# A change to a kernel

A Trainium2 kernel in raw Bass. Each change is traced through the code before it is run; then its result is given, and at the end why.

## The inputs

The reference program's inputs, by name, type and shape:

~~~text
x: float32 [32, 128, 128]
ctx_1024: float32 [32, 128, 128]
mask_Bx1xSxS2_ff0: float32 [32, 1, 128, 128]
mask_Bx1xSxS2_ik1: int32 [32, 1, 128, 128]
L0_xattn_wo_w: float32 [128, 128]
L0_xattn_wo_b: float32 [128]
L0_ffn_Wr: float32 [128, 8]
L0_ffn_br: float32 [8]
L0_ffn_W1: float32 [8, 128, 512]
L0_ffn_b1: float32 [8, 512]
L0_ffn_W2: float32 [8, 512, 128]
L0_ffn_b2: float32 [8, 128]
L1_xattn_wq: float32 [128, 128]
L1_xattn_wk: float32 [128, 128]
L1_xattn_wv: float32 [128, 128]
L1_xattn_wo: float32 [128, 128]
L1_xattn_bq: float32 [128]
L1_xattn_bk: float32 [128]
L1_xattn_bv: float32 [128]
L1_xattn_bo: float32 [128]
L1_ffn_clip_x: float32 [1]
L1_ffn_clip_down: float32 [1]
L1_ffn_w_gate: float32 [352, 128]
L1_ffn_w_up: float32 [352, 128]
L1_ffn_w_down: float32 [128, 352]
L2_xattn_Wq: float32 [128, 128]
L2_xattn_bq: float32 [128]
L2_xattn_Wk: float32 [128, 128]
L2_xattn_bk: float32 [128]
L2_xattn_Wv: float32 [128, 128]
L2_xattn_bv: float32 [128]
L2_xattn_Wo: float32 [128, 128]
L2_xattn_bo: float32 [128]
L2_ffn_slot_init: float32 [64, 128]
L2_ffn_slot_scale: float32 [64, 1]
L2_ffn_w1: float32 [64, 256]
L2_ffn_b1: float32 [64]
L2_ffn_w2: float32 [64, 64]
L2_ffn_b2: float32 [64]
L2_ffn_gru_wih: float32 [384, 128]
L2_ffn_gru_whh: float32 [384, 128]
L2_ffn_gru_bih: float32 [384]
L2_ffn_gru_bhh: float32 [384]
L2_ffn_wv: float32 [128, 128]
L2_ffn_bv: float32 [128]
L2_ffn_wo: float32 [128, 128]
L2_ffn_bo: float32 [128]
L2_ffn_tau: float32 [1]
L3_xattn_Wq: float32 [128, 1024]
L3_xattn_Wkv: float32 [128, 2048]
L3_xattn_Wout: float32 [1024, 128]
L3_xattn_bout: float32 [128]
L3_ffn_sw1: float32 [128, 256]
L3_ffn_sw2: float32 [128, 256]
L3_ffn_sw3: float32 [256, 128]
L3_ffn_ew1: float32 [8, 128, 256]
L3_ffn_ew2: float32 [8, 128, 256]
L3_ffn_ew3: float32 [8, 256, 128]
L3_ffn_rw: float32 [128, 8]
L3_ffn_rb: float32 [8]
~~~

## The kernel

This version passes the check below. Parts that the changes do not touch are left out, as marked.

~~~python
from contextlib import ExitStack
import concourse.bass as bass
import numpy as np
from concourse import mybir
F32 = mybir.dt.float32
BF16 = mybir.dt.bfloat16
F16 = mybir.dt.float16
I32 = mybir.dt.int32
ALU = mybir.AluOpType
ACT = mybir.ActivationFunctionType
AX = mybir.AxisListType.X
RMAX = bass.bass_isa.ReduceOp.max
P = 128
B, S, D = 32, 128, 128
# ... lines 15 to 17 left out
H = 16
DH = D // H
DH3 = 64
IC3 = H * DH3 // P
BLK = 8
NU = G * H // BLK
# ... lines 24 to 77 left out
def build(nc, x_d, ctx_d, ctxT_d, mask0_d, mask1_d, w_d, r_d, rank_d, we0_d, we3_d, big3_d, wg_d, wu_d, wd_d, out_d):
    with ExitStack() as stack:
# ... lines 80 to 118 left out
        va = sb("va", [P, G, H, DH + 1])
        pb = sb("pb", [P, 2, BLK * S])
        pt = sb("pt", [P, 2, BLK * S])
# ... lines 122 to 126 left out
        rc = sb("rc", [P, BLK])
        sums = sb("sums", [P, 2 * BLK])
        rcs = sb("rcs", [P, 2 * BLK])
        nm = sb("nm", [P, 2, BLK])
# ... lines 131 to 139 left out
        ps = stack.enter_context(nc.psum_tensor("ps", [P, 8, 512], F32))
# ... lines 141 to 146 left out
        def row_bcast(name, n):
            return R(name).unsqueeze(1).to_broadcast([P, n, R_AT[name][1]])
# ... lines 149 to 241 left out
        both_kinds = ["q_psum", "k_psum", "v_psum", "q_col", "k_col", "scores", "maxed", "exps", "transposed", "p_hi",
                      "p_lo", "pv", "o_recip", "normed", "oT_psum", "oT_ready", "out_psum", "bias_added"]
        att_a = attention_sems("a", both_kinds + ["q_ready", "masked", "o_read", "o_turned"])
# ... lines 245 to 252 left out
        slot = {name: isem(f"slot_{name}") for name in
                ["hid_psum", "hid", "logits", "logits_read", "shifted", "exps", "alpha", "in_psum", "in_ready", "wsum",
                 "xn_in", "gates_psum", "rz_in", "rz", "n_in", "n", "new", "newT_psum", "newT", "val_psum", "val",
                 "oT_psum", "oT", "out_psum", "out_read"]}
# ... lines 257 to 288 left out
        def router_dve(v, link, bias, sel, bank=7, n=1):
# ... lines 290 to 292 left out
            other = lg[:, :, :].unsqueeze(2).to_broadcast([P, G, E0, E0])
            own = lg[:, :, :].unsqueeze(3).to_broadcast([P, G, E0, E0])
# ... lines 295 to 299 left out
            link(v.tensor_tensor(cmp_b[:, :, :], cmp_b[:, :, :],
                                 W("below").unsqueeze(1).to_broadcast([P, G, E0 * E0]), ALU.mult))
            v.tensor_tensor(lg[:, :, :], lg[:, :, :], gs[:, 0:G].unsqueeze(2).to_broadcast([P, G, E0]),
# ... lines 303 to 307 left out
        def router_gates_dve(v, link, sel, gate, n=1):
# ... lines 309 to 311 left out
            link(v.reciprocal(gs[:, 2 * G:3 * G], gs[:, G:2 * G]))
            v.tensor_tensor(gate, gate, gs[:, 2 * G:3 * G].unsqueeze(2).to_broadcast([P, G, E0]),
# ... lines 314 to 332 left out
        def rank_pe(pe, sort, picked, bank, n_sel):
# ... lines 334 to 336 left out
            for b in range(n):
                m = pe.matmul(ps[:, bank, (b + 1) * E0:(n + 1) * E0].rearrange("p (b e) -> p b e", e=E0), ones[:, :],
                              picked[:, b:b + 1, :].to_broadcast([P, n - b, E0]), start=False, stop=(b == n - 1))
            m.then_inc(moe["rank"], 1)
        def rank_dve(v, link, sort, picked, bank, n):
# ... lines 342 to 350 left out
            link(v.tensor_tensor(filled, total.unsqueeze(2).to_broadcast([P, E0, nf]),
                                 sort.fills.unsqueeze(1).to_broadcast([P, E0, nf]), ALU.is_gt))
            link(v.tensor_reduce(n_tiles, filled, AX, ALU.add))
            link(v.tensor_tensor(product, n_tiles.unsqueeze(1).to_broadcast([P, E0, E0]),
                                 W("below").rearrange("p (e f) -> p e f", e=E0), ALU.mult))
            link(v.tensor_reduce(before, product, AX, ALU.add))
            link(v.scalar_tensor_tensor(pos, before.unsqueeze(1).to_broadcast([P, nb, E0]), float(P),
# ... lines 358 to 363 left out
        def rank_tiles_dve(v, link, sort):
# ... lines 365 to 369 left out
            link(v.tensor_tensor(compared, sort.iota.unsqueeze(2).to_broadcast([1, nt, E0]),
                                 after[0:1, :].unsqueeze(1).to_broadcast([1, nt, E0]), ALU.is_ge))
            link(v.tensor_reduce(n_before, compared, AX, ALU.add))
            v.tensor_scalar(sort.tile_e, n_before, float(E0 - 1), None, ALU.min).then_inc(moe["tiles"], 1)
        def rank_gates_dve(v, link, sort, gate):
# ... lines 375 to 380 left out
            link(v.tensor_tensor(is_later, pos, later.unsqueeze(2).to_broadcast([P, nb, E0]), ALU.is_equal))
# ... lines 382 to 386 left out
        with nc.Block() as block:
# ... lines 388 to 402 left out
            def _(g):
# ... lines 404 to 408 left out
                g.memset(h_all[:, 13:15, :].rearrange("p a t -> p (a t)")[:, 0:G * H * (DH + 1)]
                         .rearrange("p (n d) -> p n d", d=DH + 1)[:, :, DH:DH + 1], 1.0)
                g.memset(va[:, :, :, DH:DH + 1], 1.0).then_inc(setup_g, 1)
            @block.vector
            def _(v):
# ... lines 414 to 420 left out
                for t in range(7):
# ... lines 422 to 426 left out
                    link(v.reciprocal(sc[0:m, 2:3], scale))
# ... lines 428 to 446 left out
                v.reciprocal(sc[:, 5:6], sc[:, 4:5])
# ... lines 448 to 491 left out
        def mask0_add(v, out, scores, mask):
            return v.tensor_tensor(out, scores, mask.unsqueeze(1).to_broadcast([P, BLK, S]), ALU.add)
        def mask1_clip(v, out, scores, mask):
            return v.scalar_tensor_tensor(out, scores, -100.0, mask.unsqueeze(1).to_broadcast([P, BLK, S]),
                                          ALU.max, ALU.min)
        ORDER = [(layer, g) for layer in range(2) for g in range(NG)]
        NST = len(ORDER)
        NUN = NST * NU
# ... lines 500 to 511 left out
        for g in range(NP):
            for k, item in enumerate(order0):
# ... lines 514 to 516 left out
                tile_table[(TILE_PLACES[i], at, i)] = (g,) + item
        def tiles_at(place, n):
            return [tile_table[(place, n, i)] for i in range(len(TILE_PLACES)) if (place, n, i) in tile_table]
# ... lines 520 to 534 left out
        vas = [va, h_all[:, 13:15, :].rearrange("p a t -> p (a t)")[:, 0:G * H * (DH + 1)]
               .rearrange("p (b h d) -> p b h d", b=G, h=H)]
        os_ = [o, h_all[:, 16, :].rearrange("p (b d) -> p b d", b=G)]
# ... lines 538 to 550 left out
        with nc.Block() as block:
            @block.sync
            def _(sp):
                def loads(j):
                    layer, g = stream(j)
                    r = j % 2
                    if j >= 2:
                        sp.wait_ge(s["masked"], NU * (j - 1))
# ... lines 559 to 571 left out
                def load_weights(k):
                    g, t = divmod(k, NT0)
# ... lines 574 to 587 left out
                for n in range(NUN):
                    j, u = divmod(n, NU)
# ... lines 590 to 596 left out
                    for place in range(3):
                        for g, kind, t in tiles_at(place, n):
# ... lines 599 to 605 left out
                    if n == NUN - 1:
                        sp.wait_ge(s["scores"], NU * (NST - 1))
# ... lines 608 to 611 left out
            def _(pe):
# ... lines 613 to 648 left out
                def work(place, n):
                    j, u = divmod(n, NU)
# ... lines 651 to 671 left out
                    if layer is not None and here == (1, 6 if layer else 4):
                        pe.wait_ge(s["normed"], NU * j)
                        aux((s["oT_ready"], j))
                        for b in range(G):
                            m = pe.transpose(ps[:, 6, b * P:(b + 1) * P], os_[(j - 1) % 2][:, b, :], ident)
                        m.then_inc(s["oT_psum"], 1)
# ... lines 678 to 706 left out
                            m = pe.matmul(ps[:, 6, b * D:(b + 1) * D], gateT[:, b * S:(b + 1) * S], W("b2_0", E0),
                                          start=True, stop=True)
                        m.then_inc(moe["b2_psum"], 1)
                    if n == NUN + 2 and place == 0:
                        pe.wait_ge(loaded[0], so_far[0] + 16)
                        aux((s["k_col"], NG + 1))
                        pe.matmul(ps[:, 6, :], W("wk2"), keys[0][:, :], start=True, stop=True).then_inc(s["k_psum"], 1)
                    if n == NUN + 4 and place == 0:
                        aux((v_dve, NG + 1))
                        for b in range(G):
                            m = pe.matmul(ps[:, 6, b * D:(b + 1) * D], keys[0][:, b * S:(b + 1) * S], W("wv2"), start=True,
                                          stop=True)
                        m.then_inc(s["v_psum"], 1)
                    for item in tiles_at(place, n):
                        tile(*item)
                turn_y(front, 1, (front.yT_ready, 1))
                for n in range(NUN + 2 * NU):
                    if n < NUN:
                        j, u = divmod(n, NU)
                        layer, g = stream(j)
                        r = j % 2
                        b, c = divmod(u, 2)
                        if u == 0:
                            pe.wait_ge(s["q_ready"], j + 1)
                            if layer == 0:
                                pe.wait_ge(loaded[r], loaded_by[j])
                            else:
                                pe.wait_ge(s["k_col"], g + 1)
                        if n:
                            pe.wait_ge(s["masked"], n)
                        for k in range(BLK):
                            i, a = divmod(k, 2)
                            at = 32 * (2 * c + a)
                            m = pe.matmul(ps[:, a, i * S:(i + 1) * S], qms[r][at:at + 32, i, b * S:(b + 1) * S],
                                          keys[r][at:at + 32, b * S:(b + 1) * S], start=True, stop=True)
                        m.then_inc(s["scores"], 1)
                    work(0, n)
                    if 0 <= n - 1 < NUN:
                        p = n - 1
                        for k in range(BLK):
                            if k % 4 == 0:
                                if p:
                                    pe.wait_ge(s["p_lo" if k else "p_hi"], p)
                                if not k and not any(tiles_at(place, n) for place in range(3)):
                                    for i in range(IDLE_A):
                                        pe.matmul(ps[:, 2, i % 4 * P:(i % 4 + 1) * P], ident, ident, start=True, stop=True)
                                pe.wait_ge(s["exps"], 2 * p + 1 + k // 4)
                            m = pe.transpose(ps[:, 2 + k // 4, (k % 4) * S:(k % 4 + 1) * S],
                                             pb[:, p % 2, k * S:(k + 1) * S], ident)
                            if k % 4 == 3:
                                m.then_inc(s["transposed"], 1)
                    work(1, n)
                    if 0 <= n - 2 < NUN:
                        p = n - 2
                        j, u = divmod(p, NU)
                        layer, g = stream(j)
                        b, c = divmod(u, 2)
                        if u == 0:
                            pe.wait_ge(v_dve if layer else v_pool, g + 1)
                        if p:
                            pe.wait_ge(s["o_read"], p)
                        pe.wait_ge(s["p_hi"], p + 1)
                        pe.wait_ge(s["p_lo"], p + 1)
                        for k in range(BLK):
                            i, a = divmod(k, 4)
                            m = pe.matmul(ps[32 * a:32 * a + DH + 1, 4, i * S:(i + 1) * S],
                                          vas[j % 2][:, b, BLK * c + k, :], pt[:, p % 2, k * S:(k + 1) * S],
                                          start=True, stop=True)
# ... lines 775 to 780 stand in the diff
                    work(2, n)
            @block.scalar
            def _(a):
                def tile(g, kind, t):
                    k = NT0 * g + t
                    if kind == "turn":
                        first, end = quad(t, NT0)
                        a.wait_ge(moe["xT_psum"], NQ0 * g + t + 1)
                        if NQ0 * g + t >= 4:
                            of, at = divmod(NQ0 * g + t - 4, NQ0)
                            a.wait_ge(moe["hid_psum"], NT0 * of + quad(at, NT0)[1])
                        a.activation(xsT0[:, (NQ0 * g + t) % 4, 0:(end - first) * P], ps[:, 5, 0:(end - first) * P], ACT.Copy)\
                            .then_inc(moe["xT"], 1)
                    if kind == "hidden" and k % 2 == 0:
                        a.wait_ge(moe["hid_psum"], k + 1)
                        if k >= 4:
                            a.wait_ge(moe["expert"], k - 3)
                        for c in range(C0):
                            m = a.activation(hT[:, k % 4, c * P:(c + 1) * P], ps[:, 5, c * P:(c + 1) * P], ACT.Relu,
                                             bias=b1_0[:, k % NWS, c:c + 1])
                        m.then_inc(moe["hid_act"], 1)
                    if kind == "back":
                        first, end = quad(t, NT0)
                        a.wait_ge(moe["expert"], NT0 * g + end)
                        if NQ0 * g + t >= 3:
                            a.wait_ge(moe["stored"], 16 * (NQ0 * g + t - 2))
                        a.activation(ys0[:, (NQ0 * g + t) % 3, 0:end - first, :].rearrange("p t d -> p (t d)"), ps[:, 7, 0:(end - first) * D],
                                     ACT.Copy).then_inc(moe["turned_back"], 1)
                def work(place, n):
                    j, u = divmod(n, NU)
                    here = (place, u)
                    layer, g = stream(j + 1)
                    if layer == 0 and here == (2, 3):
                        a.wait_ge(front.yT_psum, g + 1)
                        a.wait_ge(s["q_ready"], j + 1)
                        a.activation(qT[:, :], ps[:, 6, :], ACT.Copy).then_inc(front.yT_ready, 1)
                    if layer == 1 and here == (1, 1):
                        a.wait_ge(s["k_psum"], g + 1)
                        a.activation(keys[(j + 1) % 2][:, :], ps[:, 6, :], ACT.Identity, bias=W("bk1"))\
                            .then_inc(s["k_col"], 1)
                    if layer == 1 and here == (1, 5):
                        a.wait_ge(late.yT_psum, g + 1)
                        a.activation(yT[:, :], ps[:, 6, :], ACT.Copy).then_inc(late.yT_ready, 1)
                    if layer == 1 and here == (1, 6):
                        a.wait_ge(s["q_psum"], g + 1)
                        a.wait_ge(s["q_ready"], j + 1)
                        a.activation(qT[:, :], ps[:, 6, :], ACT.Identity, bias=W("bq1")).then_inc(s["q_col"], 1)
                    layer, g = stream(j - 1)
                    if layer is not None and here == (0, 7 if layer else 5):
                        a.wait_ge(s["oT_psum"], j)
                        a.activation(oT[:, :], ps[:, 6, :], ACT.Copy).then_inc(s["oT_ready"], 1)
                    layer, g = stream(j - 2)
                    if layer == 0 and here == (0, 0):
                        a.wait_ge(experts.yT_psum, g + 1)
                        a.activation(yTm[:, :], ps[:, 6, :], ACT.Copy).then_inc(experts.yT_ready, 1)
                    if layer == 0 and here == (0, 1):
                        router_act(a, gates0[g % 2], g + 1)
                    if n == NUN + 2 and place == 1:
                        a.wait_ge(s["k_psum"], NG + 1)
                        a.wait_ge(s["scores"], NUN)
                        a.activation(kT[:, :], ps[:, 6, :], ACT.Identity, bias=W("bk2")).then_inc(s["k_col"], 1)
                    for item in tiles_at(place, n):
                        tile(*item)
# ... lines 844 to 856 stand in the diff
                        if p >= 2:
                            a.wait_ge(s["pv"], p - 1)
                        a.activation(pt[:, p % 2, 0:4 * S], ps[:, 2, :], ACT.Copy).then_inc(s["p_hi"], 1)
                        if not any(tiles_at(place, n) for place in range(3)):
                            a.wait_ge(s["transposed"], 2 * p + 2)
                            a.activation(pt[:, p % 2, 4 * S:8 * S], ps[:, 3, :], ACT.Copy).then_inc(s["p_lo"], 1)
                    work(1, n)
                    if n < NUN:
                        a.wait_ge(s["maxed"], n + 1)
                        for k in range(BLK):
                            m = a.activation(pb[:, n % 2, k * S:(k + 1) * S], pb[:, n % 2, k * S:(k + 1) * S], ACT.Exp,
                                             bias=nm[:, n % 2, k:k + 1])
                            if k % 4 == 3:
                                m.then_inc(s["exps"], 1)
                    work(2, n)
            @block.gpsimd
            def _(g_):
                def pow_(f, n):
                    layernorm_pool(g_, f, n)
                def values(j, g):
                    g_.wait_ge(loaded[j % 2], loaded_by[j])
                    if j >= 2:
                        g_.wait_ge(s["pv"], NU * (j - 1))
                    g_.tensor_copy(vas[j % 2][:, :, :, 0:DH].rearrange("p b h d -> p (b h) d"),
                                   ctx[:, :, :].rearrange("p b (h d) -> p (b h) d", h=H)).then_inc(v_pool, 1)
                pow_(front, 1)
                values(0, 0)
                for n in range(NUN + 2 * NU):
                    j, u = divmod(n, NU)
                    layer, g = stream(j + 1)
                    if layer == 1 and u == 0:
                        g_.wait_ge(moe["stored"], 16 * NQ0 * (g // 2 + 1))
                        if g:
                            g_.wait_ge(moe["gathered"], 16 * 2 * G * g)
                            g_.wait_ge(moe["combined"], g)
                        for k in range(2 * G):
                            e = k // G * PB + g % 2 * G + k % G
                            g_.indirect_dma_start(yg0[:, k, :], None, ys_d[g // 2],
                                                  bass.IndirectOffsetOnAxis(ap=sort0[g // 2].idx[:, e:e + 1], axis=0))\
                                .then_inc(moe["gathered"], 16)
                    if layer == 0 and u == 1:
                        pow_(front, g + 1)
                    if layer == 0 and u == 2:
                        values(j + 1, g)
                    if layer == 1 and u == 3:
                        pow_(late, g + 1)
                    if layer == 1 and u == 5:
                        g_.wait_ge(late.y_ready, g + 1)
                        g_.tensor_tensor(x_group(g), x_group(g), row_bcast("bo1", G), ALU.add).then_inc(s["bias_added"], 1)
                    layer, g = stream(j - 1)
                    if layer is not None and u == (7 if layer else 5):
                        pow_(last_ln if layer else experts, g + 1)
                    layer, g = stream(j - 2)
                    if layer == 0 and g % 2 and u >= 4:
                        p = g // 2
                        if u == 4:
                            g_.wait_ge(moe["index"], p + 1)
                            g_.wait_ge(xs_zeroed, 16 * NP)
                            if p:
                                g_.wait_ge(moe["scattered"], 16 * 2 * PB * p)
                        for k in range(4 * (u - 4), 4 * (u - 3)):
                            g_.indirect_dma_start(xs_d[p], bass.IndirectOffsetOnAxis(ap=sort0[p].idx[:, k:k + 1], axis=0),
                                                  expert_ys[(2 * p + k % PB // G) % 3][:, k % G, :], None).then_inc(moe["scattered"], 16)
                g_.wait_ge(moe["gathered"], 16 * 2 * G * NG)
                g_.wait_ge(moe["scattered"], 16 * 2 * G * NG)
            @block.vector
            def _(v):
# ... lines 924 to 930 left out
                def queries(j, there, heads_mask):
                    v.wait_ge(*there)
                    if j >= 2:
                        v.wait_ge(s["scores"], NU * (j - 1))
# ... lines 935 to 962 left out
                def work(place, n):
                    j, u = divmod(n, NU)
# ... lines 965 to 975 left out
                        v.wait_ge(loaded[(j + 1) % 2], loaded_by[j + 1])
                        link(v.tensor_scalar(mk, mk.bitcast(I32), 0.0, NEG, ALU.is_equal, ALU.mult))
                        v.tensor_scalar(mk, mk, 100.0, None, ALU.add).then_inc(mask_ready, 1)
                    if layer == 1 and here == (1, 3):
                        v.wait_ge(s["v_psum"], g + 1)
                        v.wait_ge(s["pv"], NU * j)
                        v.tensor_tensor(vas[(j + 1) % 2][:, :, :, 0:DH],
                                        ps[:, 6, :].rearrange("p (b h d) -> p b h d", b=G, h=H),
                                        R("bv1").rearrange("p (h d) -> p h d", h=H).unsqueeze(1)
                                        .to_broadcast([P, G, H, DH]), ALU.add).then_inc(v_dve, 1)
                    if layer == 1 and here == (3, 3):
                        combine(g)
                        stats(late, g, g + 1)
                    if layer == 1 and here == (3, 4):
                        v.wait_ge(late.yT_psum, g)
                        apply(late, g, g + 1)
                    if layer == 1 and here == (3, 6):
                        queries(j + 1, (s["q_col"], g + 1), W("hms"))
                    layer, g = stream(j - 1)
                    if layer == 0 and here == (3, 5):
                        v.wait_ge(s["out_psum"], j)
                        v.tensor_tensor(r0[:, :, :], tiles(6), row_bcast("wo_b0", G), ALU.add).then_inc(out_read, 1)
                        v.wait_ge(out_read, j)
                        v.scalar_tensor_tensor(x_group(g), r0[:, :, :], 0.0, x_group(g), ALU.max, ALU.add)\
                            .then_inc(x_kept, 1)
                        v.wait_ge(x_kept, g + 1)
                        stats(experts, g, g + 1)
                    if layer == 0 and here == (3, 6):
                        if g >= 3:
                            v.wait_ge(moe["scattered"], 16 * 2 * PB * ((g - 3) // 2 + 1))
                            v.wait_ge(experts.yT_psum, g - 2)
                        experts.y = expert_ys[g % 3]
                        apply(experts, g, g + 1)
                    if layer == 1 and here == (3, 7):
                        v.wait_ge(s["bias_added"], g + 1)
                        v.wait_ge(s["out_psum"], j)
                        v.tensor_tensor(x_group(g), tiles(6), x_group(g), ALU.add).then_inc(out_read, 1)
                        v.wait_ge(out_read, j)
                        stats(last_ln, g, g + 1)
                    layer, g = stream(j - 2)
                    if layer == 1 and here == (3, 0):
                        v.wait_ge(late.yT_psum, sum(kind for kind, _ in ORDER[:j + 1]))
                        apply(last_ln, g, g + 1)
                    if layer == 1 and here == (3, 1):
                        v.wait_ge(last_ln.y_ready, g + 1)
                        y3 = y[:, :, :].rearrange("p b d -> p (b d)")
                        v.tensor_copy(h_all[:, g * NC1, :], y3)
                        v.tensor_reduce(ymax[:, g:g + 1], y3, AX, ALU.max, apply_absolute_value=True)
                    layer, g = stream(j - 2)
                    if layer == 0 and here == (3, 0):
                        router_dve(v, link, "br0", picked0[g % 2], 6, g + 1)
                    if layer == 0 and here == (3, 2):
                        router_gates_dve(v, link, picked0[g % 2], gates0[g % 2], g + 1)
                        if g % 2:
                            rank_dve(v, link, sort0[g // 2], sel_z[:, 0:PB, :], 6, g // 2 + 1)
                            rank_tiles_dve(v, link, sort0[g // 2])
                            rank_gates_dve(v, link, sort0[g // 2], gates[:, :, :])
                    if layer == 0 and here == (1, 4):
                        v.wait_ge(moe["gateT_psum"], g + 1)
                        v.tensor_copy(gateT, ps[0:E0, 6, :]).then_inc(moe["gateT"], 1)
                    layer, g = stream(j - 3)
                    if layer == 0 and here == (3, 1):
                        v.wait_ge(moe["b2_psum"], g + 1)
                        v.tensor_tensor(x_group(g), tiles(6), x_group(g), ALU.add).then_inc(moe["b2_added"], 1)
                    if n == NUN + 4 and place == 1:
                        v.wait_ge(s["v_psum"], NG + 1)
                        v.wait_ge(s["pv"], NU * (NST - 1))
# ... lines 1043 to 1049 stand in the diff
                queries(0, (front.yT_ready, 1), W("hm"))
                for n in range(NUN + 2 * NU):
                    work(0, n)
                    if 0 <= n - 4 < NUN:
                        p = n - 4
                        j, u = divmod(p, NU)
                        b, c = divmod(u, 2)
                        turned = ps[:, 4, 2 * P:4 * P].rearrange("p (k d) -> p k d", d=32)
                        v.wait_ge(s["o_turned"], p + 1)
                        v.reciprocal(rc[:, :], turned[:, :, DH]).then_inc(s["o_recip"], 1)
                        v.wait_ge(s["o_recip"], p + 1)
                        if u == 0 and j >= 2:
                            v.wait_ge(s["oT_psum"], j - 1)
                        v.tensor_tensor(os_[j % 2][:, b, c * 64:(c + 1) * 64].rearrange("p (k d) -> p k d", d=DH),
                                        turned[:, :, 0:DH], rc[:, :].unsqueeze(2).to_broadcast([P, BLK, DH]), ALU.mult)\
                            .then_inc(s["normed"], 1)
                    if n < NUN:
                        j, u = divmod(n, NU)
                        layer, g = stream(j)
                        b = u // 2
                        if u == 0:
                            v.wait_ge(*((mask_ready, g + 1) if layer else (loaded[j % 2], loaded_by[j])))
                        v.wait_ge(s["scores"], n + 1)
                        if n >= 2:
                            v.wait_ge(s["transposed"], 2 * (n - 1))
                        buf = pb[:, n % 2, :].rearrange("p (j k) -> p j k", k=S)
                        (mask1_clip if layer else mask0_add)(v, buf, ps[:, 0:2, :].rearrange("p a (j k) -> p (a j) k", k=S),
                                                             masks[j % 2][:, b, :]).then_inc(s["masked"], 1)
                        v.wait_ge(s["masked"], n + 1)
                        if n >= 2:
                            v.wait_ge(s["exps"], 2 * (n - 1))
                        v.tensor_reduce(nm[:, n % 2, :], buf, AX, ALU.max, negate=True).then_inc(s["maxed"], 1)
                    work(1, n)
                    if 0 <= n - 1 < NUN and any(tiles_at(place, n) for place in range(3)):
                        p = n - 1
                        v.wait_ge(s["transposed"], 2 * p + 2)
                        if p >= 2:
                            v.wait_ge(s["pv"], p - 1)
                        v.tensor_copy(pt[:, p % 2, 4 * S:8 * S], ps[:, 3, :]).then_inc(s["p_lo"], 1)
                    work(2, n)
                    work(3, n)
        next_iteration()
        xq = [pt[:, 0, n * 256:(n + 1) * 256].bitcast(BF16) for n in range(2)]
        xqT = [pt[:, 1, n * 256:(n + 1) * 256].bitcast(BF16) for n in range(2)]
        FF_ORDER = list(range(1, NG)) + [0]
        IDLE_B = 3
        spread = hT[:, 7, 0:P]
        with nc.Block() as block:
            @block.sync
            def _(sp):
                sp.dma_start(big[:, 0:SLOTS3], big3_d).then_inc(large_loaded, 16)
                sp.dma_start(big[:, CONST3:INDEX3], rank_d).then_inc(large_loaded, 16)
                for j, g in enumerate(FF_ORDER):
                    if g:
                        sp.wait_ge(moe["hid_dve"], (j + 1) * NC1)
                        sp.dma_start(h_d[g][:, 0:NC1 - 1, :], h_all[:, g * NC1:g * NC1 + NC1 - 1, :]).then_inc(h_stored, 16)
                        sp.dma_start(h_d[g][0:CH1[-1][1], NC1 - 1, :], h_all[0:CH1[-1][1], g * NC1 + NC1 - 1, :])\
                            .then_inc(h_stored, 16)
                sp.wait_ge(large_loaded, 16 * (n_large + 2))
                sp.wait_ge(h_stored, 32 * (NG - 1))
            @block.tensor
            def _(pe):
                t_out = ps[:, 7, 0:256].bitcast(BF16)
                def spread_max(n):
                    pe.wait_ge(max_spread, n)
                    pe.transpose(ps[:, 6, 0:P], spread, ident).then_inc(max_turned, 1)
                def turn(j):
                    pe.wait_ge(front.y_ready, j + 1)
                    if j:
                        pe.wait_ge(front.yT_ready, j)
                    for b in range(G):
                        m = pe.transpose(t_out[:, b * P:(b + 1) * P], xq[j % 2][:, b * D:(b + 1) * D], identb[:, :])
                    m.then_inc(front.yT_psum, 1)
                def idle_work(count):
                    for k in range(count):
                        pe.matmul(ps[:, 7, 256 + k % 2 * P:256 + (k % 2 + 1) * P], ident, ident, start=True, stop=True)
                spread_max(1)
                idle_work(IDLE_B * NC1)
                turn(0)
                for j in range(NG):
                    pe.wait_ge(front.yT_ready, j + 1)
                    for c, (at, m) in enumerate(CH1):
                        if j:
                            pe.wait_ge(moe["silu"], (j - 1) * NC1 + c + 1)
                            pe.wait_ge(moe["hid_dve"], (j - 1) * NC1 + c + 1)
                        pe.matmul(ps[0:m, c, :], wgq[:, at:at + m], xqT[j % 2], start=True, stop=True)
                        pe.matmul(ps[0:m, 3 + c, :], wuq[:, at:at + m], xqT[j % 2], start=True, stop=True)\
                            .then_inc(moe["hid_psum"], 1)
                        idle_work(IDLE_B)
                    if j + 1 < NG:
                        turn(j + 1)
                spread_max(2)
            @block.scalar
            def _(a):
                def scaled(j):
                    source = h_all[:, FF_ORDER[j] * NC1, :]
                    a.activation(source, source, ACT.Identity, scale=sc[:, 11:12], bias=sc[:, 12:13]).then_inc(x_copied, 1)
                def rounded(j):
                    a.wait_ge(quantised, j + 1)
                    if j >= 2:
                        a.wait_ge(front.yT_psum, j - 1)
                    a.activation(xq[j % 2], h_all[:, FF_ORDER[j] * NC1, :], ACT.Identity, bias=sc[:, 13:14])\
                        .then_inc(front.y_ready, 1)
                def turned(j):
                    a.wait_ge(front.yT_psum, j + 1)
                    if j >= 2:
                        a.wait_ge(moe["hid_psum"], (j - 1) * NC1)
                    a.activation(xqT[j % 2], ps[:, 7, 0:256].bitcast(BF16), ACT.Copy).then_inc(front.yT_ready, 1)
                a.wait_ge(scales, 1)
                scaled(0)
                scaled(1)
                rounded(0)
                turned(0)
                a.wait_ge(scales, 2)
                for j in range(NG):
# ... lines 1165 to 1168 left out
                    for c, (at, m) in enumerate(CH1):
                        if c == NC1 - 1 and j + 1 < NG:
                            turned(j + 1)
# ... lines 1172 to 1178 left out
            def _(v):
                link = linker(v, steps)
                def spread_max(n, parts):
# ... lines 1182 to 1186 left out
                    v.reciprocal(sc[:, 11:12], sc[:, 10:11]).then_inc(scales, 1)
# ... lines 1188 to 1214 left out
        L2_AT = [[NU * g + u if g < FILL else NU * FILL + 2 * NU * (g - FILL) + 2 * u for u in range(NU)] for g in range(NG)]
# ... lines 1216 to 1220 left out
        units = sorted([(L2_AT[g][u], 2, g, u) for g in range(NG) for u in range(NU)] +
# ... lines 1222 to 1289 left out
        order = [(hs, place, item) for (hs, place) in sorted(pe_items) for item in pe_items[(hs, place)]]
        hidden_order = [item[0::2] for _, _, item in order if item[1] == "hidden"]
        assert hidden_order == [(g, i) for g in range(ND) for i in range(NTILE)]
        assert [item[0::2] for _, _, item in order if item[1] == "output"] == hidden_order
# ... lines 1294 to 1306 left out
        for hs, place, item in order:
            g, kind, i = item
            if kind in ("turn", "hidden"):
                bank = TAIL_BANKS[uses % len(TAIL_BANKS)] if hs >= TAIL else BANK_X
                uses += hs >= TAIL
                x_bank[item], x_before[item] = bank, x_last.get(bank)
# ... lines 1313 to 1331 left out
        vas = [va, slot512(0, 2)[:, 0:G * H * (DH + 1)].rearrange("p (b h d) -> p b h d", b=G, h=H)]
# ... lines 1333 to 1375 left out
        with nc.Block() as block:
            @block.sync
            def _(sp):
                def load_weights(k):
                    g, t = divmod(k, NT)
                    if g < ND and (t == 0 or k < NW3):
                        sp.wait_ge(moe["tiles"], g + 1)
                    if k >= NW3:
                        gb, tb = divmod(k - NW3, NT)
# ... lines 1385 to 1445 left out
            def _(pe):
# ... lines 1447 to 1498 left out
                def work(place, hs):
# ... lines 1500 to 1524 left out
                    for b in range(G):
                        g = find([at[b] for at in ROW_AT], hs)
                        if g is not None and place == 0:
                            pe.wait_ge(n2["o_read"], number[(2, g, 2 * b + 1)] + 1)
                            bank_a((n2["row_added"], G * g + b + 1))
                            for e in range(4):
                                c, i = divmod(e, 2)
# ... lines 1532 to 1594 left out
                    if g is not None and place == 0:
                        pe.wait_ge(slot["in_ready"], g + 1)
                        bank_b((slot["xn_in"], g + 1))
                        for b in range(G):
                            q, a = divmod(b, 2)
# ... lines 1600 to 1626 left out
                    if g is not None and place in (0, 2):
# ... lines 1628 to 1633 left out
                        m.then_inc(slot["oT_psum"], 1)
# ... lines 1635 to 1662 left out
                    for item in tile_items(place, hs):
                        tile(*item)
                def values(hs):
                    p = unit_at.get(hs - 2)
                    if p is not None:
# ... lines 1668 to 1672 left out
                        if layer == 2:
                            b, c = divmod(t, 2)
                            if t == 0 and g:
                                pe.wait_ge(v_dve, g)
                            for k in range(BLK):
                                i, a = divmod(k, 4)
                                m = pe.matmul(ps[32 * a:32 * a + DH, BANK_PV, i * S:(i + 1) * S],
                                              vas[g % 2][:, b, BLK * c + k, 0:DH], pt[:, p % 2, k * S:(k + 1) * S],
# ... lines 1681 to 1690 left out
                def scores(n):
# ... lines 1692 to 1695 left out
                    if layer == 2:
                        b, c = divmod(t, 2)
# ... lines 1698 to 1701 left out
                        for k in range(BLK):
                            i, a = divmod(k, 2)
# ... lines 1704 to 1715 left out
                def dense(kind, i):
                    if kind == "hidden":
                        e, c = divmod(i, 2)
# ... lines 1719 to 1747 left out
                for hs in range(FIRST, LAST + 1):
# ... lines 1749 to 1751 left out
                    work(0, hs)
                    p = unit_at.get(hs - 1)
                    for half in range(2):
# ... lines 1755 to 1764 left out
                        if half == 0:
                            values(hs)
                            work(1, hs)
                            if follows in alternating:
                                scores(follows)
                    work(2, hs)
# ... lines 1771 to 1774 left out
            def _(a):
# ... lines 1776 to 1803 left out
                def work(place, hs):
                    if place == 1:
                        for item in evacuations(place, hs):
                            tile(*item)
# ... lines 1808 to 1840 left out
                    if g and place == 2:
                        a.wait_ge(n2["k_psum"], g)
                        if g >= 2:
                            a.wait_ge(n2["scores"], number[(2, g - 2, NU - 1)] + 1)
# ... lines 1845 to 1871 left out
                    if g is not None and place in (1, 2):
                        half = place - 1
                        a.wait_ge(slot["oT_psum"], 2 * g + half + 1)
# ... lines 1875 to 1890 left out
                    if place == 2:
                        for item in evacuations(place, hs):
                            tile(*item)
                for hs in range(FIRST, LAST + 1):
                    n, p = unit_at.get(hs), unit_at.get(hs - 1)
                    for half in range(2):
# ... lines 1897 to 1906 left out
                        if half == 0:
# ... lines 1908 to 1912 left out
                            work(1, hs)
                    p = unit_at.get(hs - 2)
                    if p is not None:
                        _, layer, g, t = units[p]
                        a.wait_ge(n2["pv"], p + 1)
                        if layer == 2:
                            k = NU * g + t
# ... lines 1920 to 1929 left out
                    work(2, hs)
# ... lines 1931 to 1938 left out
            def _(g_):
# ... lines 1940 to 1944 left out
                def norm(n, half):
# ... lines 1946 to 1948 left out
                    g_.tensor_tensor(p4, p4, r4.unsqueeze(2).to_broadcast([P, 4, S]), ALU.mult).then_inc(n2["p_normed"], 1)
# ... lines 1950 to 2003 left out
            def _(v):
# ... lines 2005 to 2013 left out
                def quantise(g, n):
                    block, kind = divmod(n, 3)
# ... lines 2016 to 2059 left out
                def work(place, hs):
                    for item in hidden_rows(place, hs):
                        tile(*item)
# ... lines 2063 to 2106 left out
                    if g is not None and place == 1:
                        v.wait_ge(down_psum, g + 1)
                        v.tensor_tensor(r0[:, :, :], tiles(BANK_B), dscB[:, :].unsqueeze(1).to_broadcast([P, G, D]),
# ... lines 2110 to 2120 left out
                    if g and place == 1:
                        v.wait_ge(n2["v2_psum"], g)
                        if g >= 2:
                            v.wait_ge(n2["pv"], number[(2, g - 2, NU - 1)] + 1)
                        v.tensor_tensor(vas[g % 2][:, :, :, 0:DH],
                                        ps[:, BANK_B, :].rearrange("p (b h d) -> p b h d", b=G, h=H),
                                        R("bv2").rearrange("p (h d) -> p h d", h=H).unsqueeze(1)
                                        .to_broadcast([P, G, H, DH]), ALU.add).then_inc(v_dve, 1)
# ... lines 2129 to 2151 left out
                    if g is not None and place == 2:
# ... lines 2153 to 2156 left out
                        v.tensor_tensor(slg, slg, stop8[:, :, 0:1].to_broadcast([P, G, SLOTS]), ALU.subtract)\
                            .then_inc(slot["shifted"], 1)
                    g = slot_at(hs, 4)
                    if g is not None and place == 1:
# ... lines 2161 to 2163 left out
                        slink(v.reciprocal(srow[:, G:2 * G], srow[:, 0:G]))
                        v.tensor_tensor(alpha, alpha, srow[:, G:2 * G].unsqueeze(2).to_broadcast([P, G, SLOTS]),
                                        ALU.mult).then_inc(slot["alpha"], 1)
                    g = slot_at(hs, 5)
                    if g is not None and place == 1:
# ... lines 2169 to 2171 left out
                        slink(v.reciprocal(srow[:, 10:12], srow[:, 8:10]))
# ... lines 2173 to 2183 left out
                    if g is not None and place == 1:
                        v.wait_ge(slot["rz"], g + 1)
                        v.wait_ge(slot["xn_in"], g + 1)
                        slink(v.scalar_tensor_tensor(rz[:, :, 0:D], rz[:, :, 0:D], 1.0,
                                                     hn_c[:, :].unsqueeze(1).to_broadcast(both), ALU.add, ALU.mult))
# ... lines 2189 to 2195 left out
                    if g is not None and place == 2:
                        v.wait_ge(slot["val_psum"], g + 1)
                        if g:
                            v.wait_ge(slot["oT_psum"], 2 * g)
# ... lines 2200 to 2234 left out
                def dense(kind, i):
                    x = x_group(NG - 1)
                    if kind == "hidden":
                        e, c = divmod(i, 2)
# ... lines 2239 to 2258 left out
                def hs_rows():
                    return hs_c[:, :].unsqueeze(1).to_broadcast(both)
# ... lines 2261 to 2267 left out
                def sums_inv(n, half):
# ... lines 2269 to 2272 left out
                    v.reciprocal(rcs[:, at:at + 4], sums[:, at:at + 4]).then_inc(n2["sums_turned"], 1)
                for hs in range(FIRST, LAST + 1):
# ... lines 2275 to 2281 left out
                    work(1, hs)
# ... lines 2283 to 2289 left out
                    work(2, hs)
# ... lines 2291 to 2302 left out
def kernel(**inputs):
# ... lines 2304 to 2310 left out
    def head_rows(v):
        out = np.zeros((P, 4, D), np.float32)
        for block in range(4):
            for k in range(4):
                at = (4 * block + k) * DH
                out[32 * k:32 * k + DH, block, :] = v[at:at + DH, :]
        return out.reshape(P, 4 * D)
    h_of = np.arange(P) // DH % 4
    head = (h_of[:, None] == np.arange(4)[None, :]).astype(np.float32)
    below = np.tile((np.arange(E0)[None, :] < np.arange(E0)[:, None]).astype(np.float32).reshape(1, -1), (P, 1))
    parts = {
# ... lines 2322 to 2331 left out
        "rw3": a["L3_ffn_rw"], "hm": head, "hms": head * np.float32(DH ** -0.5),
# ... lines 2333 to 2367 left out
~~~

## The check

Each version is built for the chip and then run in the instruction-level simulator with its race detector on. The run must end, and the outputs must be finite and agree with the reference within bounds. A version can fail by a data race, a semaphore race, a deadlock, NaN or inf, wrong values, a read of memory that it has not written, or a refusal by the build. The simulator fills memory that was never written with NaN and refuses most reads of bytes that still belong to an earlier tile. The race detector takes semaphore waits and drains, with what follows from them, as order. Queue order serves between TensorE's matmuls and transposes, except in the row-tile case below; on another engine it does not order a compute instruction's write after an earlier compute instruction's read, whatever the distance. It also counts as data races, when nothing orders them, two engines on one PSUM bank and 32-partition quadrant, reads included; two matmuls from different row tiles of one tiling mode into one bank and quadrant; and two Pool instructions in which different Q7 cores both read or both write the same 16 partitions, the cores being counted from each operand's start partition. A wait on an engine's compute instruction covers its earlier compute instructions. Most reads of SBUF or PSUM bytes last written under another tensor's name are refused, padding included.

## Change 1, to the kernel above

~~~diff
--- before.py
+++ after.py
@@ -775,6 +775,8 @@
                         m.then_inc(s["pv"], 1)
                     if 0 <= n - 3 < NUN:
                         pe.wait_ge(s["o_read"], n - 2)
+                        if n - 3:
+                            pe.wait_ge(s["normed"], n - 3)
                         for i in range(2):
                             m = pe.transpose(ps[:, 4, (2 + i) * P:(3 + i) * P], ou[:, i * S:(i + 1) * S], ident)
                         m.then_inc(s["o_turned"], 1)
@@ -844,13 +846,13 @@
                 a.wait_ge(front.yT_psum, 1)
                 a.activation(qT[:, :], ps[:, 6, :], ACT.Copy).then_inc(front.yT_ready, 1)
                 for n in range(NUN + 2 * NU):
-                    work(0, n)
                     if 0 <= n - 3 < NUN:
                         p = n - 3
                         a.wait_ge(s["pv"], p + 1)
                         if p:
-                            a.wait_ge(s["normed"], p)
+                            a.wait_ge(s["o_turned"], p)
                         a.activation(ou[:, :], ps[:, 4, 0:2 * S], ACT.Copy).then_inc(s["o_read"], 1)
+                    work(0, n)
                     if 0 <= n - 1 < NUN:
                         p = n - 1
                         a.wait_ge(s["transposed"], 2 * p + 1)
@@ -1043,7 +1045,7 @@
                         v.tensor_tensor(va[:, :, :, 0:DH], ps[:, 6, :].rearrange("p (b h d) -> p b h d", b=G, h=H),
                                         R("bv2").rearrange("p (h d) -> p h d", h=H).unsqueeze(1)
                                         .to_broadcast([P, G, H, DH]), ALU.add).then_inc(v_dve, 1)
-                    for item in tiles_at(place, n):
+                    for item in tiles_at(place - 1, n) if place in (1, 2) else tiles_at(2, n - 1) if place == 0 else ():
                         tile(*item)
                 stats(front, 0, 1)
                 apply(front, 0, 1)
~~~

### Trace

1. Hunks in order.
   - PE, unit p = n-3: adds `pe.wait_ge(s["normed"], n - 3)` before the transposes of `ou` into bank 4, columns 256-511. It is skipped at n = 3.
   - ScalarE: the `ou` copy (bank 4, columns 0-255) moves ahead of `work(0, n)`. Its wait changes from `s["normed"], p` to `s["o_turned"], p`.
   - VectorE: expert tiles shift one slot later. Place 0 tiles run at place 1, place 1 tiles at place 2, and place 2 tiles of n-1 at place 0 of n.

2. Bank 4 users. PE pv writes columns 0-255 (`ps[32 * a:32 * a + DH + 1, 4, i * S:...]`). ScalarE reads 0-255 on all partitions. PE transposes write 256-511. VectorE reads 256-511 through `turned`, in `v.reciprocal` and the normalising `tensor_tensor`. All four share one 2 KiB bank and every quadrant. The Trainium skill's PSUM page says two different engines on one bank and quadrant collide even at disjoint columns, reads against reads included. Each pair of engines therefore needs an order.

3. New PE wait, values. At n = 3 there is none, and nothing has yet been normalised. At n = 4 it wants normed >= 1, which VectorE posts for unit 0 at its n = 4. At n = 20 it wants 17, posted for unit 16 at VectorE n = 20. At n = NUN+2 it wants NUN-1. Does it cycle? VectorE's norm at n waits `o_turned` >= n-3, posted by PE at n-1. That norm sits ahead of VectorE's mask of n, which needs scores n, issued earlier on PE in the same iteration. No cycle. This wait orders the overwrite of `turned` by the next transpose.

4. The `ou` buffer. ScalarE rewrites it for unit p after `o_turned` >= p, so PE has finished reading unit p-1. PE reads it after `o_read` >= n-2 = p+1. Both directions on `ou` stay closed.

5. ScalarE read against VectorE read of bank 4: does anything still order them? Take n = 4.
   - ScalarE, unit 1: waits pv >= 2 and o_turned >= 1, then reads bank 4.
   - VectorE, unit 0: waits o_turned >= 1, then reads bank 4 twice and posts normed = 1.
   - pv = 2 is posted by PE at n = 3, before o_turned = 1 on the same queue. One event thus releases both readers.
   - Formerly ScalarE waited normed >= 1, which put its read after VectorE's.

6. Could an indirect wait supply that order? ScalarE's queue before this copy ends with n = 3: transposed >= 5, possibly transposed >= 6, maxed >= 4. maxed = 4 comes from VectorE's n = 3 reduce, ahead of the n = 4 norm. PE's o_turned = 1 follows only work up to PE n = 3, where the new normed wait is skipped. In the other direction, VectorE's norm waits on o_turned and o_recip, neither of which follows ScalarE's unit 1 copy. No edge exists either way.

7. A middle trip, n = 20. ScalarE unit 17 waits pv >= 18 and o_turned >= 17. VectorE unit 16 waits o_turned >= 17. PE's wait at n = 19 covers normed >= 16, units 0-15 only, so unit 16 is uncovered. The same holds on the last trip, n = NUN+2, between ScalarE unit NUN-1 and VectorE unit NUN-2.

8. PE pv write against the VectorE read. At n = 4, pv of unit 2 waits o_read >= 2, p_hi >= 3, p_lo >= 3. o_read = 2 used to carry normed >= 1 and now carries only o_turned >= 1. p_lo = 3 comes from ScalarE or VectorE at n = 3, before the norm of unit 0. The scores wait, masked >= 4, is also from VectorE n = 3. The new normed wait sits after these matmuls. pv of unit 2 may therefore write bank 4 while VectorE reads unit 0: a second unordered pair.

9. Tile shift on VectorE. The tile body is left out, so its own waits cannot be checked. By place, each tile still runs after the PE work of its place: place 2 of n-1 at VectorE's start of n, place 0 of n before the p_lo copy. The printed lines show no cycle. ScalarE's moved copy needs only PE results of n-1, so its move ahead of `work(0, n)` adds no cycle either.

10. Weighing. Deadlock is not shown, and values and memory coverage look intact. The missing normed edge leaves ScalarE and VectorE both reading bank 4 after the same o_turned event, first at n = 4, on every schedule. Since reads count on one bank and quadrant, a PSUM bank conflict report is forecast, with the pv write as a companion.

Verdict before the run: it fails with a data race (chance of passing: 4 in 100).

### Result

The version failed with a data race.

~~~text
PsumBankConflict: PSUM bank conflict (core 0): Activation READ(ps) and the earlier DVE READ(ps) both use PSUM bank 4, partitions 0-31, and nothing orders them: the earlier instruction is DVE instruction #109 and engine Activation is only synchronized with DVE instructions through #108.
Prior Instruction I-11673 : DVE Reciprocal wait:S[o_turned_a]>=1 out=[dt.float32@rc_set:[[8, 128], [1, 8]]] in=[dt.float32@ps_set+2312:[[4096, 128], [32, 8]]]  update:S[o_recip_a]++1
Current Instruction I-8552 : ACT Activation wait:S[o_turned_a]>=1 out=[dt.float32@ou_set:[[256, 128], [1, 256]]] in=[dt.float32@ps_set+2048:[[4096, 128], [1, 256]], 0, 1, 0] func=ActivationFunctionType.Copy  update:S[o_read_a]++1
~~~

## Trying a fix

Steps 5 and 8. I-8552 and I-11673 both wait only `o_turned_a` >= 1 and read bank 4. VectorE must wait for the next unit's `o_read`, which leaves ScalarE free of `normed`; PE's `pv` matmuls then need `normed` themselves.

~~~diff
--- before.py
+++ after.py
@@ -766,4 +766,6 @@
                         if p:
                             pe.wait_ge(s["o_read"], p)
+                        if p > 1:
+                            pe.wait_ge(s["normed"], p - 1)
                         pe.wait_ge(s["p_hi"], p + 1)
                         pe.wait_ge(s["p_lo"], p + 1)
@@ -1059,4 +1061,5 @@
                         turned = ps[:, 4, 2 * P:4 * P].rearrange("p (k d) -> p k d", d=32)
                         v.wait_ge(s["o_turned"], p + 1)
+                        v.wait_ge(s["o_read"], min(p + 2, NUN))
                         v.reciprocal(rc[:, :], turned[:, :, DH]).then_inc(s["o_recip"], 1)
                         v.wait_ge(s["o_recip"], p + 1)
~~~

ScalarE reads unit p + 1 before VectorE normalises unit p, and both PE writes follow `normed`. ScalarE's next read waits for the next `o_turned`, so it stays behind VectorE. The last unit's count is capped at NUN. ScalarE's copy needs only PE's earlier trip, so no cycle appears. What remains is an order that the old `normed` wait carried to left-out work, or a fault in the shifted tiles. Chance of passing: 77 in 100.

The patched version passed the check.

The pass confirms that the patched version orders every bank 4 pair that the race detector saw; the patched version was not run on a chip. It cures the fault and keeps the change's parts. It gives up the freedom to normalise a unit before the next unit's `ou` copy. "Must wait" is too strong: `a.wait_ge(s["normed"], p)` also orders the two reads. "Wait only" holds for the waits that the message prints on the two instructions; in the code ScalarE also has `a.wait_ge(s["pv"], p + 1)`, 2 here, before its copy. Neither patch hunk was tested alone.

## Why change 1 failed

The deciding rule stands in the stated check and in the Trainium skill's PSUM page: two engines on one bank and quadrant conflict, even read against read at disjoint columns. Before the change, `a.wait_ge(s["normed"], p)` put each copy after the previous unit's norm, and `o_read` carried that order on to PE.

The fault is real on the chip: that page measured ScalarE-read with VectorE-read raising `PSUM_COLLISION`, with colliding readers mostly getting wrong data when the accesses overlap.

The trace in hindsight. The first forecast was right, and step 5 decided it. Step 6's list of ScalarE waits is incomplete: n = 3 also has `pv` >= 1, and `work(2, n)` can wait on `front.yT_psum` and `q_ready` there; the message, with ScalarE synchronized only through DVE #108, shows that none of them follows unit 0's norm. Step 8's second pair follows from the printed waits, but the message stopped at the first pair, so no run showed it; the patched version orders it with the `normed` wait before the `pv` matmuls. Step 9 rested on left-out tile bodies; the patched version keeps that tile shift and passes in the simulator. The added `normed` wait before the transposes is now covered by the one before `pv`, except at n = NUN + 2, where no `pv` is left to issue.

To carry over. When a wait on one PSUM reader's completion is swapped for a wait on the producer that also releases that reader, check whether the two engines still read the same bank and quadrant in order, and whether other waits borrowed that order.
